# A change to a kernel

A Trainium2 kernel in raw Bass. Each change is traced through the code before it is run; then its result is given, and at the end why.

## The inputs

From the reference program:

~~~python
kernel_name = 'mk_adj_preln_d2_adj_128_8f1b4a'
~~~

The reference program's inputs, by name, type and shape:

~~~text
x: float32 [16, 1024, 128]
adj: float32 [1024, 1024]
L0_gnn_weight: float32 [128, 128]
L0_gnn_bias: float32 [128]
L1_gnn_w3_w: float32 [128, 256]
L1_gnn_w3_b: float32 [128]
L1_gnn_u3_w: float32 [128, 128]
L1_gnn_u3_b: float32 [128]
L1_gnn_w4_w: float32 [128, 256]
L1_gnn_w4_b: float32 [128]
L1_gnn_w5_w: float32 [128, 256]
L1_gnn_w5_b: float32 [128]
L1_gnn_u5_w: float32 [128, 128]
L1_gnn_u5_b: float32 [128]
~~~

## The kernel

This version passes the check below. Parts that the changes do not touch are left out, as marked.

~~~python
import concourse.bass as bass
from concourse import mybir
from contextlib import ExitStack
def gnn_kernel(nc, x, adj, w0, b0, w3, b3, u3, c3, w4, b4, w5, b5, u5, c5, out):
    F32 = mybir.dt.float32
    F16 = mybir.dt.float16
    I32 = mybir.dt.int32
    ACT = mybir.ActivationFunctionType
    ALU = mybir.AluOpType
    BATCHES, NODES, D = x.shape
    P = 128
    BLOCKS = NODES // P
    HALF = NODES // 2
    HB = BLOCKS // 2
    GROUPS = BATCHES // 4
    STEPS = 5
    END = STEPS - 1
    ROUNDS = 2 + 2 * STEPS
    EPS = 1e-5
    K_A0, K_S1, K_S2, K_A1, K_S3, K_B1, K_S4 = range(7)
    KS = 7
    STEP_ORDER = (K_A0, K_S1, K_S2, K_A1, K_S3, K_B1, K_S4)
    LAYER_ORDER = (K_A0, K_S1, K_S2, K_S3, K_A1, K_B1, K_S4)
    FIRST_ORDER = (K_A0, K_A1, K_S1, K_S2, K_S3, K_B1, K_S4)
    K_Y12 = KS
    DIRECT = ((0, K_A0, K_A1), (2, K_A0, K_A1), (3, K_Y12, K_S4), (1, K_Y12, K_S4))
    DIRECT_RANK = {0: 0, 2: 1, 3: 2, 1: 3}
    PLACE = {K_A0: 0, K_A1: 1, K_B1: 3, K_S2: 4, K_S4: 5, K_S3: 6, K_S1: 7}
    QUARTERS = (0, 3, 2, 1)
    POS = {0: 0, 3: 1, 2: 2, 1: 3}
    SIDES = (slice(0, 4, 3), slice(1, 3))
    SCALE16 = 1024.0
    TOP_EXP = 12
    M_SCALE = 2.0 ** -21
    M_EXP = 10 - 21
    EXP_UNIT = float(1 << 23)
    LEAST_EXP = 37.0
    NEWTON_STEPS = 3
    MOMENT_OPS = 6 + 4 * NEWTON_STEPS
    OPENING_OPS = 5 + 3 * NEWTON_STEPS
    RSQRT_GUESS = float(0x5F3759DF)
# ... lines 42 to 45 left out
    with ctx:
        def sb(name, shape, dt=F32):
            return ctx.enter_context(nc.sbuf_tensor(name, shape, dt))
        def two(name, shape, dt=F32):
            return [sb(f"{name}_{s}", shape, dt) for s in range(2)]
        def bank(name):
            return ctx.enter_context(nc.psum_tensor(name, [P, HALF], F32))
        def sem(name):
            return ctx.enter_context(nc.semaphore(name))
# ... lines 55 to 74 left out
        GATES, CAND = range(2)
# ... lines 76 to 81 left out
        BZ, BR, BV = range(3)
# ... lines 83 to 97 left out
        END_PLACE = ((0, 1, 2, 3), (0, 4, 2, 7))
        END_PARTS = ((slice(0, 2), slice(2, 4)), (slice(0, 8, 4), slice(2, 8, 5)))
# ... lines 100 to 120 left out
        ps_a, ps_b, ps_c = bank("ps_a"), bank("ps_b"), bank("ps_c")
        ps_u = [bank(f"ps_u{k}") for k in range(3)]
        ps_v = [bank(f"ps_v{k}") for k in range(2)]
        U_BANK = {0: ps_u[0], 3: ps_u[1], 2: ps_u[2], 1: ps_u[0]}
        V_BANK = {0: ps_v[0], 3: ps_v[1], 2: ps_v[0], 1: ps_v[1]}
        L_BANK = {0: ps_v[0], 3: ps_v[1], 2: ps_u[0], 1: ps_u[1]}
        END_BANK = {0: ps_u[0], 3: ps_u[1], 2: ps_u[2], 1: ps_a}
        ps_adj = ps_u + ps_v
        P_BANK = {K_A0: ps_a, K_S1: ps_c, K_S2: ps_a, K_A1: ps_b, K_S3: ps_a, K_B1: ps_a, K_S4: ps_c}
        OPENS = (K_A0, K_S1, K_A1)
        def direct_bank(g, q):
            return (ps_a, ps_b, ps_c)[(DIRECT_RANK[q] + g) % 3]
        w0_in = sem("w0_in")
        weights_in = sem("weights_in")
# ... lines 135 to 160 left out
        first_in = [[sem(f"first_in{s}{k}") for k in range(2)] for s in range(2)]
        prod_done = sem("prod_done")
        r_done = sem("r_done")
        z_done = sem("z_done")
# ... lines 165 to 174 left out
        evac_done = sem("evac_done")
# ... lines 176 to 187 left out
        m_lo_done = sem("m_lo_done")
# ... lines 189 to 206 left out
        def quarter(t, q):
            return t[:, HB * q:HB * (q + 1), :]
        def flat(t):
            return t.rearrange("p b d -> p (b d)")
        def rows(t, b0_, k0):
            return t[:, b0_:b0_ + HB, :].rearrange("p b (q k) -> p b q k", k=BLOCKS)[:, :, :, k0:k0 + HB]
        A11, A12 = rows(adj_in, 0, 0), rows(adj_in, 0, HB)
        A21, A22 = rows(adj_in, HB, 0), rows(adj_in, HB, HB)
        T_ROWS = {K_A0: A11, K_A1: A12, K_Y12: A21, K_S4: A22, K_S1: A11, K_S2: t2_rows, K_S3: A21, K_B1: A12}
        T_ORDER = (K_A0, K_A1, K_Y12, K_S4, K_S1, K_S2, K_S3, K_B1)
        def t_block(half, k):
            return y12[half] if k == K_Y12 else (t_hi, t_lo)[half][:, k, :, :]
        T_RANK = {k: n for n, k in enumerate(T_ORDER)}
        T_SUMMED = {K_S1: 1, K_S2: 2, K_S3: 3, K_B1: 4}
        def all_rounds(layer, step):
            layer(0, 0)
            layer(0, 1)
            for p in range(GROUPS):
                for t in range(END):
                    step(p, t, 0)
                    step(p, t, 1)
                if p + 1 < GROUPS:
                    layer(p + 1, 0)
                step(p, END, 0)
                if p + 1 < GROUPS:
                    layer(p + 1, 1)
                step(p, END, 1)
        def final(p):
            return p == GROUPS - 1
        def layer_before(p, t, slot):
            if slot == 0 and t == 0 and p == 0:
                return 0, 1
            if t == END and not final(p):
                return p + 1, slot
            return None
        def n_step(p, t, slot):
            return 2 * STEPS * p + 2 * t + slot
        def n_sum(p, t, slot):
            return 2 * END * p + 2 * t + slot
        def n_layer(p, slot):
            return 2 * p + slot
        def in_ny(p, slot):
            return slot == (0 if p > 0 else 1)
        def g_step(p, t, slot):
            return ROUNDS * p + 2 + 2 * t + slot + (slot + 1 if t == END and not final(p) else 0)
        def g_layer(p, slot):
            return slot if p == 0 else ROUNDS * (p - 1) + 10 + 2 * slot
        def made(g, k, order=STEP_ORDER):
            return KS * g + order.index(k) + 1
        def made_direct(g, q):
            return KS * (g + 1) if DIRECT_RANK[q] == 3 else KS * g + DIRECT_RANK[q] + 1
        def step_of(s):
            p, rest = divmod(s, 2 * STEPS)
            return p, rest // 2, rest % 2
        def order_of(p, t, slot):
            return FIRST_ORDER if p == 0 and t == 0 and slot == 0 else STEP_ORDER
        def sums_made(s):
            p, t, slot = step_of(s)
            return n_sum(p, t, slot) + 1 if t < END else 2 * END * (p + 1)
        def steps_ahead(p, t, slot, dt, to_slot):
            return t == dt and slot == to_slot and not final(p)
        def moments(e, p, layer, slot):
            n, op = n_layer(p, slot), moment_op[layer]
            c = MOMENT_OPS * n
            st, v, t, r, g = stats[slot], var_eps[slot], newton[slot], rstd[slot], gap[slot]
            def wait_apart(done):
                e.wait_ge(op, c + done)
                e.sem_inc(moment_asked, 1)
            e.wait_ge(stats_done[layer], n + 1)
            e.tensor_tensor(mean[slot][:, :], st[:, :, 1], st[:, :, 4], op=ALU.add)
            e.tensor_tensor(g[:, :], st[:, :, 1], st[:, :, 4], op=ALU.subtract)
            e.tensor_tensor(v[:, :], st[:, :, 2], st[:, :, 5], op=ALU.add).then_inc(op, 1)
            e.wait_ge(op, c + 1)
            e.tensor_tensor(g[:, :], g[:, :], g[:, :], op=ALU.mult)
# ... lines 281 to 331 left out
        def n_place_free(e, p, layer, slot, part):
            ks = ((K_A0, K_A1), (K_B1,), (K_S1, K_S2), (K_S3, K_S4))[part]
            if layer == 0 and slot == 1 and p > 0:
                e.wait_ge(prod_done, max(made(g_layer(p, 0), k, LAYER_ORDER) for k in ks))
            elif layer == 0 and p > 1:
                e.wait_ge(prod_done, KS * (g_step(p - 1, 0, 0) + 1))
                e.wait_ge(out_ready, 4 * (p - 1))
            elif layer == 0 and p > 0:
                e.wait_ge(prod_done, KS * (g_step(0, 0, 1) + 1))
                for k in range(2):
                    e.wait_ge(first_in[1][k], 4 * 16)
            elif layer == 1 and slot == 0 and p > 0:
                e.wait_ge(prod_done, max(made(g_layer(p, 1), k, LAYER_ORDER) for k in ks))
            elif layer == 1 and slot == 1 and p > 0:
                e.wait_ge(prod_done, max(made(g_step(p - 1, END, 1), k) for k in ks))
            elif layer == 1 and slot == 1:
                e.wait_ge(prod_done, KS * (g_layer(0, 1) + 1))
        block = ctx.enter_context(nc.Block())
        @block.sync
        def _(sp):
            def batches(p, slot):
                return slice(4 * p + 2 * slot, 4 * p + 2 * slot + 2)
            def load_x(p, slot):
                n = n_layer(p, slot)
                if n == 3:
                    sp.wait_ge(t_lo_done, (KS + 1) * HB)
                if n >= 4:
                    sp.wait_ge(stored[n % 4], 16 * (n // 4))
                sp.dma_start(xr[n % 4].rearrange("p (n b) d -> p n (b d)", n=2),
                             x_dram[:, batches(p, slot), :]).then_inc(x_loaded[n % 4], 16)
            def store(p, slot):
                n = n_layer(p, slot)
                sp.wait_ge(out_ready, 2 * n + 2)
                sp.dma_start(out_dram[:, batches(p, slot), :],
                             xr[n % 4].rearrange("p (n b) d -> p n (b d)", n=2)
                             ).then_inc(stored[n % 4], 16)
            def turn(p, t, slot, g):
                s, e = n_step(p, t, slot), n_sum(p, t, slot)
                if t == 0 and slot == 0:
                    for k in range(2):
                        sp.wait_ge(first_in[1][k], 4 * 16 * (p + 1))
                for k, hi_done, hi, lo_done, lo in (
                        (K_A0, (h16_hi_done, 2 * s + 1), h16_hi[slot][:, 0, :],
                         (h16_lo_done, 2 * s + 1), h16_lo[slot][:, 0, :]),
                        (K_S1, (s16_hi_done, 2 * e + 1), s16_hi[:, 0, :], (s16_lo_done, 2 * e + 1), s16_lo[:, 0, :]),
                        (K_S2, (s16_hi_done, 2 * e + 1), s16_hi[:, 1, :], (s16_lo_done, 2 * e + 1), s16_lo[:, 1, :]),
                        (K_A1, (h16_hi_done, 2 * s + 2), h16_hi[slot][:, 1, :],
                         (h16_lo_done, 2 * s + 2), h16_lo[slot][:, 1, :]),
                        (K_S3, (s16_hi_done, 2 * e + 2), s16_hi[:, 2, :], (s16_lo_done, 2 * e + 2), s16_lo[:, 2, :]),
                        (K_B1, (h16_hi_done, 2 * s + 1), h16_hi[slot][:, 3, :],
                         (h16_lo_done, 2 * s + 1), h16_lo[slot][:, 3, :]),
                        (K_S4, (s16_hi_done, 2 * e + 2), s16_hi[:, 3, :], (s16_lo_done, 2 * e + 2), s16_lo[:, 3, :])):
                    sp.wait_ge(prod_done, made(g, k))
                    sp.wait_ge(*hi_done)
                    sp.dma_start_transpose(nx_hi[:, PLACE[k], :, :], hi).then_inc(turned_hi[k], 16)
                    sp.wait_ge(*lo_done)
                    sp.dma_start_transpose(nx_lo[:, PLACE[k], :, :], lo).then_inc(turned_lo[k], 16)
            def turn_end(p, slot):
                s = n_step(p, END, slot)
                if slot == 0:
                    for k in (K_S1, K_S2, K_S3, K_S4):
                        sp.wait_ge(turned_hi[k], 16 * 2 * END * (p + 1))
                        sp.wait_ge(turned_lo[k], 16 * 2 * END * (p + 1))
                else:
                    for k in range(2):
                        sp.wait_ge(first_in[0][k], 4 * 16 * (p + 2))
                for q in QUARTERS:
                    done, place = 2 * s + 1 + POS[q] // 2, END_PLACE[slot][q]
                    if slot == 1 and q != 2:
                        sp.wait_ge(prod_done, made(g_step(p + 1, 0, 0), {0: K_A0, 3: K_S1, 1: K_S2}[q]))
                    sp.wait_ge(h16_hi_done, done)
                    sp.dma_start_transpose(n16_hi[slot][:, place, :, :], h16_hi[slot][:, q, :]
                                           ).then_inc(last_hi_in[q] if final(p) else end_hi_in[q // 2], 16)
                    sp.wait_ge(h16_lo_done, done)
                    sp.dma_start_transpose(n16_lo[slot][:, place, :, :], h16_lo[slot][:, q, :]
                                           ).then_inc(last_lo_in[q] if final(p) else end_lo_in[q // 2], 16)
            def turn_first(p, slot):
                n = n_layer(p, slot)
                if p > 0:
                    for k in range(2):
                        sp.wait_ge(end_hi_in[k], 2 * 16 * (n - 1))
                        sp.wait_ge(end_lo_in[k], 2 * 16 * (n - 1))
                for q in range(4):
                    for done, source, dest in ((n_hi_done[1], ny_hi if in_ny(p, slot) else nx_hi, h16_hi[slot]),
                                               (n_lo_done[1], ny_lo if in_ny(p, slot) else nx_lo, h16_lo[slot])):
                        sp.wait_ge(done, 4 * n + 1 + q // 2)
                        sp.dma_start_transpose(dest[:, q, :].rearrange("p (b n) -> p b n", b=HB),
                                               flat(source[:, q, :, :])).then_inc(first_in[slot][q // 2], 16)
            load_x(0, 0)
            for b in range(BLOCKS):
                sp.dma_start(adj_in[:, b, :], adj_dram[b, :, :]).then_inc(adj_in_done[b], 16)
            load_x(0, 1)
            def layer(p, slot):
                if p == 0 and slot == 1:
                    turn_first(0, 0)
                elif slot == 1:
                    turn_end(p - 1, 0)
            def step(p, t, slot):
                g = g_step(p, t, slot)
                if t == 0 and slot == 0 and p > 0:
                    store(p - 1, 0)
                    turn_end(p - 1, 1)
                if t == 0 and slot == 1:
                    turn_first(p, 1)
                if steps_ahead(p, t, slot, 1, 0):
                    load_x(p + 1, 0)
                if t == 2 and slot == 1 and p > 0:
                    store(p - 1, 1)
                if steps_ahead(p, t, slot, 2, 1):
                    load_x(p + 1, 1)
                if t == END and slot == 1:
                    if final(p):
                        turn_end(p, 0)
                    else:
                        turn_first(p + 1, 0)
                elif t == END:
                    turn(p, t - 1, 1, g)
                elif slot == 1:
                    turn(p, t, 0, g)
                elif t > 0:
                    turn(p, t - 1, 1, g)
            all_rounds(layer, step)
            n = n_layer(GROUPS - 1, 0)
            for k, batch in enumerate((1, 0)):
                sp.wait_ge(out_ready, 2 * n + 1 + k)
                sp.dma_start(out_dram[:, BATCHES - 4 + batch, :], xr[n % 4][:, BLOCKS * batch:BLOCKS * (batch + 1), :
                                                                            ].rearrange("p b d -> p (b d)")
                             ).then_inc(stored[n % 4], 16)
            n = n_layer(GROUPS - 1, 1)
            for q in QUARTERS:
                sp.wait_ge(out_ready, 2 * n + 1 + POS[q])
                sp.dma_start(out_dram[:, BATCHES - 2 + q // 2, (q % 2) * HB * D:(q % 2 + 1) * HB * D],
                             flat(quarter(xr[n % 4], q))).then_inc(stored[n % 4], 16)
            for k in range(4):
                sp.wait_ge(stored[k], 16 * (GROUPS // 2 + {n % 4: 3, (n - 1) % 4: 1}.get(k, 0)))
        @block.gpsimd
        def _(pool):
# ... lines 469 to 499 left out
            def bias_x(p, slot):
                n = n_layer(p, slot)
                pool.wait_ge(b0_in, 16)
                pool.wait_ge(y_ready[0], 4 * n + 4)
                pool.dma_start(xr[n % 4], b0_rows[:, :].unsqueeze(1).to_broadcast([P, 2 * BLOCKS, D]),
                               accum_op=ALU.add).then_inc(x_biased[slot], 16)
            def normalise_late(slot):
                n = n_layer(0, slot)
                pool.wait_ge(moment_op[1], MOMENT_OPS * (n + 1))
                pool.wait_ge(n_lo_done[slot], 8 - 4 * slot)
                for b in range(2 * HB, 4 * HB):
                    last = nc.gpsimd.tensor_scalar(ysc[:, b, :], xr[n][:, b, :], rstd[slot][:, b:b + 1],
                                                   shift[slot][:, b:b + 1], ALU.mult, ALU.add)
                last.then_inc(y_late_op, 1)
                pool.wait_ge(y_late_op, slot + 1)
                nc.gpsimd.tensor_scalar(ysc[:, 2 * HB:4 * HB, :], ysc[:, 2 * HB:4 * HB, :], 0.0, None, ALU.max
                                        ).then_inc(y_late_done, 1)
# ... lines 517 to 533 left out
        def _(pe):
# ... lines 535 to 549 left out
            def transpose_weights():
                pe.wait_ge(w_scaled, 1)
                pe.wait_ge(t_lo_done, HB * (T_RANK[K_S1] + 1))
                pe.wait_ge(m_lo_done, 3)
                for k in range(1, 6):
                    last = nc.tensor.transpose((ps_v[1], ps_c)[k // 5][:, (k - 1) % 4 * D:((k - 1) % 4 + 1) * D],
                                               w_raw[:, k, :], ident[:, :])
                last.then_inc(wT_done, 1)
            def block_product(k, a_hi, a_lo, js=range(HB)):
                opens, o = k in OPENS, P_BANK[k]
                for j in js:
                    for n, (a, b) in enumerate(((a_hi, t_hi), (a_hi, t_lo), (a_lo, t_hi))):
                        last = nc.tensor.matmul(o[:, :], a[:, PLACE[k], j, :], b[:, k, j, :],
                                                start=(opens and j == 0 and n == 0), stop=(j == HB - 1 and n == 2),
                                                skip_group_check=not opens)
                if js[-1] == HB - 1:
                    last.then_inc(prod_done, 1)
            def bank_free(g, k):
                if g == 2 and k in (K_A0, K_A1):
                    pe.wait_ge(m_lo_done, 4 * g - (1 if k == K_A0 else 0))
                elif k == K_A0 and g > 0:
                    pe.wait_ge(m_lo_done, 4 * (g - 1) + 1 + POS[2])
                elif k == K_S1 and g > 0:
                    pe.wait_ge(c_done, 3 * g)
                elif k == K_S2:
                    pe.wait_ge(evac_done, 3 * g + 1)
                elif k == K_S3:
                    pe.wait_ge(evac_done, 3 * g + 2)
                elif k == K_B1:
                    pe.wait_ge(evac_done, 3 * g + 3)
                elif k == K_S4:
                    pe.wait_ge(c_done, 3 * g + 2)
            def direct_product(g, q):
                o = direct_bank(g, q)
                if g == 0 and DIRECT_RANK[q] == 3:
                    pe.wait_ge(m_lo_done, 1)
                elif g == 1:
                    pe.wait_ge(m_lo_done, DIRECT_RANK[q] + 2)
                batch = q // 2
                for half, k in enumerate(DIRECT[DIRECT_RANK[q]][1:]):
                    pe.wait_ge(t_hi_done, HB * (T_RANK[k] + 1))
# ... lines 591 to 593 left out
                    for j in range(HB):
                        for n, (a, b) in enumerate(((ny_hi, 0), (ny_hi, 1), (ny_lo, 0))):
                            last = nc.tensor.matmul(o[:, :], a[:, 4 * g + q - q % 2 + half, j, :],
                                                    t_block(b, k)[:, j, :], start=(half == 0 and j == 0 and n == 0),
                                                    stop=(half == 1 and j == HB - 1 and n == 2))
                last.then_inc(prod_done, KS - 3 if DIRECT_RANK[q] == 3 else 1)
            def split_count(n, k):
                return 4 * n + {K_A0: 1, K_A1: 1, K_B1: 2, K_S1: 3, K_S2: 3, K_S3: 4, K_S4: 4}[k]
            def layer_product(p, slot, k, js=range(HB)):
                n = n_layer(p, slot)
                if js[0] == 0:
                    bank_free(g_layer(p, slot), k)
                    pe.wait_ge(n_hi_done[0], split_count(n, k))
                    pe.wait_ge(n_lo_done[0], split_count(n, k))
                block_product(k, ny_hi, ny_lo, js)
            def rest_of_layer(p, slot):
                layer_product(p, slot, K_S1)
                layer_product(p, slot, K_S2)
                layer_product(p, slot, K_A1, range(HB // 2))
                layer_product(p, slot, K_S3)
                layer_product(p, slot, K_A1, range(HB // 2, HB))
                layer_product(p, slot, K_B1)
                layer_product(p, slot, K_S4)
            def step_product(p, t, slot, k):
                bank_free(g_step(p, t, slot), k)
                if p == 0 and t == 0 and slot == 0:
                    pe.wait_ge(t_hi_done, HB * (T_RANK[k] + 1))
# ... lines 621 to 633 left out
            def product(bank_out, w, a_hi, a_lo, q, start=True, stop=True, reopen=False):
                nc.tensor.matmul(bank_out[:, :], w_hi[:, w, :], a_hi[:, q, :], start=start, stop=False,
                                 skip_group_check=reopen)
                nc.tensor.matmul(bank_out[:, :], w_hi[:, w, :], a_lo[:, q, :], start=False, stop=False,
                                 skip_group_check=reopen)
                return nc.tensor.matmul(bank_out[:, :], w_lo[:, w, :], a_hi[:, q, :], start=False, stop=stop,
                                        skip_group_check=reopen)
            def u_product(slot, q):
                product(U_BANK[q], UZR, h16_hi[slot], h16_lo[slot], q, stop=False)
            def r_product(g, q):
                pe.wait_ge(m_hi_done, 4 * g + POS[q] + 1)
                pe.wait_ge(m_lo_done, 4 * g + POS[q] + 1)
                product(U_BANK[q], WR, m_hi, m_lo, q, start=False).then_inc(r_done, 1)
            def z_product(s, q):
                pe.wait_ge(r_ready, 4 * s + POS[q] + 1)
                product(U_BANK[q], WZR, m_hi, m_lo, q, start=False, reopen=True).then_inc(z_done, 1)
            def v_product(s, q):
                if 4 * s + POS[q] >= 2:
                    pe.wait_ge(cand_ready, 4 * s + POS[q] - 1)
                product(V_BANK[q], WV, m_hi, m_lo, q, stop=False)
                pe.wait_ge(rh_hi_done, 4 * s + POS[q] + 1)
                pe.wait_ge(rh_lo_done, 4 * s + POS[q] + 1)
                product(V_BANK[q], UV, rh_hi, rh_lo, q, start=False).then_inc(v_done, 1)
            def layer_out(p, slot, q):
                g, n = g_layer(p, slot), n_layer(p, slot)
                pe.wait_ge(m_hi_done, 4 * g + (DIRECT_RANK if p == 0 else POS)[q] + 1)
                pe.wait_ge(m_lo_done, 4 * g + (DIRECT_RANK if p == 0 else POS)[q] + 1)
                for k in range(HB):
                    c = slice(k * P, (k + 1) * P)
                    out_block = L_BANK[q][:, k * D:(k + 1) * D]
                    nc.tensor.matmul(out_block, m_hi[:, q, c], w_hi[:, L0, :], start=True, stop=False)
                    nc.tensor.matmul(out_block, m_hi[:, q, c], w_lo[:, L0, :], start=False, stop=False)
                    last = nc.tensor.matmul(out_block, m_lo[:, q, c], w_hi[:, L0, :], start=False, stop=True)
                last.then_inc(l0_done, 1)
            def layer(p, slot):
                if p == 0 and slot == 0:
                    transpose_rows(K_A0)
                    transpose_rows(K_A1, range(1))
                    pe.wait_ge(top_op, 4)
                    nc.tensor.matmul(ps_c[:, 0:2 * P], ones[:, :], top_diag[:, :, :].rearrange("p k n -> p (k n)"),
                                     start=True, stop=True).then_inc(top_spread, 1)
                    transpose_rows(K_A1, range(1, HB))
                    direct_product(0, 0)
                    transpose_rows(K_Y12)
# ... lines 678 to 680 left out
                    direct_product(0, 3)
                    transpose_rows(K_S1)
                    direct_product(0, 1)
                    transpose_rows(K_S2)
                    transpose_weights()
                elif p == 0:
                    direct_product(1, 0)
                    pe.wait_ge(w_hi_done, 2)
                    pe.wait_ge(w_lo_done, 2)
                    pe.wait_ge(t_hi_done, HB * (T_RANK[K_S2] + 1))
                    pe.wait_ge(t_lo_done, HB * (T_RANK[K_S2] + 1))
                    for q in QUARTERS:
                        layer_out(0, 0, q)
# ... lines 694 to 703 left out
                else:
                    s = n_step(p - 1, END, 0) if slot == 1 else n_step(p - 1, END - 1, 1)
                    layer_product(p, slot, K_A0)
                    v_product(s, 2)
                    v_product(s, 1)
                    rest_of_layer(p, slot)
            def step(p, t, slot):
                g, s, before = g_step(p, t, slot), n_step(p, t, slot), layer_before(p, t, slot)
                step_product(p, t, slot, K_A0)
                if before is None:
                    v_product(s - 1, 2)
                    v_product(s - 1, 1)
                else:
# ... lines 717 to 719 left out
                    for q in QUARTERS[3:] if p == 0 and t == 0 else QUARTERS:
                        layer_out(*before, q)
                if order_of(p, t, slot) == FIRST_ORDER:
                    step_product(p, t, slot, K_A1)
                    step_product(p, t, slot, K_S1)
                    step_product(p, t, slot, K_S2)
                else:
                    step_product(p, t, slot, K_S1)
                    step_product(p, t, slot, K_S2)
                    step_product(p, t, slot, K_A1)
                step_product(p, t, slot, K_S3)
                if t == 0:
# ... lines 732 to 762 left out
            def turn_kept(q):
                pe.wait_ge(kept_done, POS[q] + 1)
                for k in range(HB):
                    c = slice(k * P, (k + 1) * P)
                    nc.tensor.matmul(END_BANK[q][:, c], h[1][:, q, c], minus_ident, start=(k == 0), stop=True,
                                     skip_group_check=(k > 0))
            def turn_moved(q):
                pe.wait_ge(moved_done, POS[q] + 1)
                for k in range(HB):
                    c = slice(k * P, (k + 1) * P)
                    last = nc.tensor.matmul(END_BANK[q][:, c], cand[:, q, c], ident[:, :], start=False,
                                            stop=True, skip_group_check=True)
                last.then_inc(end_done, 1)
            def turn_state(q):
                pe.wait_ge(last_h_done, POS[q] + 1)
                for k in range(HB):
                    c = slice(k * P, (k + 1) * P)
                    last = nc.tensor.transpose(END_BANK[q][:, c], cand[:, q, c], ident[:, :])
                last.then_inc(end_done, 1)
# ... lines 782 to 788 left out
        def _(act):
# ... lines 790 to 800 left out
            def round_rows(k, js=range(HB)):
                for j in js:
                    unit = HB * T_RANK[k] + j
                    act.wait_ge(adjT_done, unit + 1)
                    nc.scalar.activation(t_block(0, k)[:, :, j * P:(j + 1) * P],
                                         ps_adj[unit % len(ps_adj)][:, :].rearrange("p (i q) -> p i q", q=P),
                                         ACT.Identity, scale=top_scale[:, 0:1]).then_inc(t_hi_done, 1)
            def round_weights():
                act.wait_ge(w0_in, 16)
                nc.scalar.activation(w_hi[:, L0, :], w_raw[:, L0, :], ACT.Identity, scale=top_scale[:, 1:2]
                                     ).then_inc(w_hi_done, 1)
            def round_turned_weights():
                act.wait_ge(wT_done, 1)
                nc.scalar.activation(w_hi[:, 1:5, :].rearrange("p k d -> p (k d)"), ps_v[1][:, :], ACT.Copy)
                nc.scalar.activation(w_hi[:, 5, :], ps_c[:, 0:D], ACT.Copy).then_inc(w_hi_done, 1)
            def ysc_free(p, layer, slot):
                if layer == 0 and slot == 0 and p > 0:
                    act.wait_ge(n_lo_done[1], 4 * n_layer(p - 1, 1) + 4)
                elif layer == 0 and slot == 1:
                    act.wait_ge(n_lo_done[0], 4 * n_layer(p, 0) + 4)
                elif layer == 1 and slot == 0:
                    act.wait_ge(n_lo_done[0], 4 * n_layer(p, 1) + 4)
                elif layer == 1 and slot == 1:
                    act.wait_ge(n_lo_done[1], 4 * n_layer(p, 0) + 4)
            def normalise(p, layer, slot, quarters=range(4)):
                n = n_layer(p, slot)
                act.wait_ge(moment_op[layer], MOMENT_OPS * (n + 1))
                if quarters[0] == 0:
                    ysc_free(p, layer, slot)
                source = xr[n % 4]
                for q in quarters:
                    for b in range(HB * q, HB * (q + 1)):
                        last = nc.scalar.activation(ysc[:, b, :], source[:, b, :], ACT.Relu,
                                                    bias=shift[slot][:, b:b + 1], scale=rstd[slot][:, b:b + 1])
                    last.then_inc(y_ready[layer], 3 if p == 0 and layer == 1 and q == 1 else 1)
            def round_n(p, layer, slot, part):
                n, dest = n_layer(p, slot), nx_hi if layer == 1 and not in_ny(p, slot) else ny_hi
                rows4 = ysc[:, :, :].rearrange("p (q b) d -> p q (b d)", q=4)
                dest8 = dest[:, :, :, :].rearrange("p k b d -> p k (b d)")
                if part < 2:
                    act.wait_ge(y_ready[layer], 4 * n + 2 * part + 2)
                else:
                    act.wait_ge(n_sum_done[layer], 4 * n + part + 1)
                if p == 0 and layer == 1 and part == 1:
                    act.wait_ge(y_late_done, slot + 1)
                n_place_free(act, p, layer, slot, part)
                at = ((slice(0, 2), slice(0, 2)), (slice(3, 4), slice(3, 4)) if layer == 0 else
                      (slice(2, 4), slice(2, 4)), (slice(0, 4, 3), slice(4, 8, 3)), (slice(1, 3), slice(5, 7)))[part]
                if layer == 0 and p == 0:
                    at = (slice(2 * part, 2 * part + 2), slice(4 * slot + 2 * part, 4 * slot + 2 * part + 2))
                nc.scalar.activation(dest8[:, at[1], :], rows4[:, at[0], :], ACT.Copy
                                     ).then_inc(n_hi_done[layer], 2 if layer == 0 and p == 0 else 1)
            def round_h(s, slot, side):
                act.wait_ge(h_ready, 2 * s + side + 1)
                nc.scalar.activation(h16_hi[slot][:, SIDES[side], :], h[slot][:, SIDES[side], :], ACT.Copy
                                     ).then_inc(h16_hi_done, 1)
            def round_s(p, t, slot, part):
                e = n_sum(p, t, slot)
                act.wait_ge(s_done, 4 * e + 2 * part + 2)
                for k in ((K_S1, K_S2), (K_S3, K_S4))[part]:
                    if e > 0:
                        act.wait_ge(turned_hi[k], 16 * e)
                if p > 0 and t == 0 and slot == 0:
                    act.wait_ge(out_ready, 4 * p - 2)
                nc.scalar.activation(s16_hi[:, 2 * part:2 * part + 2, :], state_sum[:, 2 * part:2 * part + 2, :],
                                     ACT.Copy).then_inc(s16_hi_done, 1)
            def evacuate(g, s, n, order=STEP_ORDER):
                k, q = ((K_A0, 0), (K_S2, 1), (K_S3, 3))[n]
                act.wait_ge(prod_done, made(g, k, order))
                if s > 0:
                    act.wait_ge(h_ready, 2 * (s - 1) + 1 + POS[q] // 2)
                if g > 2:
                    act.wait_ge(m_lo_done, 4 * (g - 1) + POS[q] + 1)
                nc.scalar.activation(m_sum[:, q, :], ps_a[:, :], ACT.Copy).then_inc(evac_done, 1)
            def round_m(g, q, order=STEP_ORDER):
                if g < 2:
                    if g == 1:
                        act.wait_ge(l0_done, POS[q] + 1)
                    act.wait_ge(prod_done, made_direct(g, q))
                    source = direct_bank(g, q)[:, :]
                elif q == 2:
                    act.wait_ge(prod_done, made(g, K_B1, order))
                    source = ps_a[:, :]
                else:
# ... lines 885 to 887 left out
            def candidate(s, q):
                act.wait_ge(v_done, 4 * s + POS[q] + 1)
                nc.scalar.activation(cand[:, q, :], V_BANK[q][:, :], ACT.Tanh,
                                     bias=bias[:, BV:BV + 1], scale=w_inv[:, CAND:CAND + 1]).then_inc(cand_ready, 1)
            def sigmoid_r(s, q):
                act.wait_ge(r_done, 4 * s + POS[q] + 1)
                nc.scalar.activation(rh[:, q, :], U_BANK[q][:, :], ACT.Sigmoid, bias=bias[:, BR:BR + 1],
                                     scale=w_inv[:, GATES:GATES + 1]).then_inc(r_ready, 1)
            def sigmoid_z(s, q):
                act.wait_ge(z_done, 4 * s + POS[q] + 1)
                if q == 0 and s > 0:
                    act.wait_ge(zdiff_done, 2 * s)
                    act.wait_ge(s16_lo_done, 2 * sums_made(s - 1))
                nc.scalar.activation(z[:, q, :], U_BANK[q][:, :], ACT.Sigmoid, bias=bias[:, BZ:BZ + 1],
                                     scale=w_inv[:, GATES:GATES + 1]).then_inc(z_ready, 1)
            def round_rh(s, q):
                act.wait_ge(rh_done, 4 * s + POS[q] + 1)
                nc.scalar.activation(rh_hi[:, q, :], rh[:, q, :], ACT.Copy).then_inc(rh_hi_done, 1)
            def layer(p, slot):
                g = g_layer(p, slot)
                if p == 0 and slot == 0:
                    normalise(0, 0, 0)
                    act.wait_ge(top_ready, 1)
                    round_rows(K_A0)
                    round_n(0, 0, 0, 0)
                    round_rows(K_A1)
                    round_n(0, 0, 0, 1)
                    round_rows(K_Y12)
# ... lines 916 to 920 left out
                    round_n(0, 0, 1, 0)
                    round_rows(K_S1)
                    normalise(0, 0, 1, range(2, 4))
                    round_m(g, 3)
                    round_n(0, 0, 1, 1)
                    round_m(g, 1)
                    round_rows(K_S2)
                    round_turned_weights()
                    act.wait_ge(bias_done, 1)
                elif p == 0:
                    round_m(g, 0)
                    round_m(g, 2)
# ... lines 933 to 940 left out
                else:
# ... lines 942 to 947 left out
                    candidate(s, 1)
                    evacuate(g, s + 1, 0, LAYER_ORDER)
                    round_h(s, other, 0)
                    evacuate(g, s + 1, 1, LAYER_ORDER)
                    round_h(s, other, 1)
                    if slot == 0:
                        normalise(p, 0, 1, range(1))
                    evacuate(g, s + 1, 2, LAYER_ORDER)
                    round_m(g, 0, LAYER_ORDER)
                    round_m(g, 3, LAYER_ORDER)
# ... lines 958 to 967 left out
            def step(p, t, slot):
                g, s, before = g_step(p, t, slot), n_step(p, t, slot), layer_before(p, t, slot)
                first0, first1 = t == 0 and slot == 0, t == 0 and slot == 1
                if before is None:
                    before_t = t if slot == 1 else (t - 1) % STEPS
                    before_p = p if s % (2 * STEPS) > 0 else p - 1
                    sums = before_t < END
                    candidate(s - 1, 3)
                    if steps_ahead(p, t, slot, 2, 1):
                        normalise(p + 1, 0, 0, range(1))
                    if steps_ahead(p, t, slot, 3, 0):
                        normalise(p + 1, 0, 0, range(2, 3))
                    if first0:
                        normalise(p, 1, 1, range(2))
                    if first1:
                        round_n(p, 1, 1, 3)
                    candidate(s - 1, 2)
                    candidate(s - 1, 1)
                    evacuate(g, s, 0)
                    round_h(s - 1, 1 - slot, 0)
                    if steps_ahead(p, t, slot, 2, 1):
                        normalise(p + 1, 0, 0, range(1, 2))
                    if steps_ahead(p, t, slot, 3, 0):
                        normalise(p + 1, 0, 0, range(3, 4))
                    if first0:
                        normalise(p, 1, 1, range(2, 3))
                    round_h(s - 1, 1 - slot, 1)
                    evacuate(g, s, 1)
                    if sums:
                        round_s(before_p, before_t, 1 - slot, 0)
                        round_s(before_p, before_t, 1 - slot, 1)
                    if first0:
                        round_n(p, 1, 1, 0)
                        normalise(p, 1, 1, range(3, 4))
                        round_n(p, 1, 1, 1)
                else:
                    if t == 0:
                        round_n(p, 1, 0, 3)
                    if t == END and slot == 0:
                        normalise(p + 1, 0, 1, range(2, 4))
                    if t == END and slot == 1:
                        round_n(p + 1, 1, 0, 0)
                        normalise(p + 1, 1, 0, range(2, 4))
                    evacuate(g, s, 0, order_of(p, t, slot))
                    if t == END and slot == 0:
                        round_n(p + 1, 0, 1, 0)
                        round_n(p + 1, 0, 1, 1)
                    if t == END and slot == 1:
                        round_n(p + 1, 1, 0, 1)
                    evacuate(g, s, 1, order_of(p, t, slot))
                    if t == 0:
                        round_m(g, 0)
                evacuate(g, s, 2, order_of(p, t, slot))
                if p > 0 or not first0:
                    round_m(g, 0)
# ... lines 1023 to 1066 left out
        def _(dve):
            def block_top(b):
                dve.wait_ge(adj_in_done[b], 16)
                last = nc.vector.tensor_reduce(block_max[:, b:b + 1], adj_in[:, b, :], axis=mybir.AxisListType.X,
                                               op=ALU.max, apply_absolute_value=True)
                if b == BLOCKS - 1:
                    last.then_inc(top_op, 1)
# ... lines 1074 to 1100 left out
            def sum_rows(k):
                if k == K_S1:
                    dve.wait_ge(adjT_done, HB)
                    nc.vector.tensor_sub(A11, A21, A11).then_inc(t_sum_done, 1)
                elif k == K_S2:
                    dve.wait_ge(t_sum_done, 1)
                    nc.vector.tensor_sub(t2_rows, A22, A11).then_inc(t_sum_done, 1)
                elif k == K_S3:
                    dve.wait_ge(adjT_done, 3 * HB)
                    nc.vector.tensor_sub(A21, A22, A21).then_inc(t_sum_done, 1)
# ... lines 1111 to 1114 left out
            def rest_rows(k, js=range(HB)):
                for j in js:
                    unit = HB * T_RANK[k] + j
                    dve.wait_ge(t_hi_done, unit + 1)
                    hi, lo = (t_block(half, k)[:, :, j * P:(j + 1) * P] for half in range(2))
                    nc.vector.scalar_tensor_tensor(
                        out=lo, in0=ps_adj[unit % len(ps_adj)][:, :].rearrange("p (i q) -> p i q", q=P),
                        scalar=top_scale[:, 0:1], in1=hi, op0=ALU.mult, op1=ALU.subtract
                        ).then_inc(t_lo_done, 1)
            def sum_weights():
                dve.wait_ge(weights_in, 5 * 16)
                nc.vector.tensor_add(w_raw[:, WZR:WV + 1, :], w_in[:, 0:6:2, :], w_in[:, 1:6:2, :]
                                     ).then_inc(w_sum, 1)
                dve.wait_ge(w_sum, 1)
                nc.vector.tensor_sub(w_raw[:, WZR, :], w_raw[:, WZR, :], w_raw[:, WR, :]).then_inc(w_sum, 1)
                dve.wait_ge(w_sum, 2)
                nc.vector.tensor_reduce(w_max[:, :], w_raw[:, WZR:UV + 1, :], axis=mybir.AxisListType.X, op=ALU.max,
                                        apply_absolute_value=True).then_inc(w_maxed, 1)
            def sum_biases():
                dve.wait_ge(biases_in, 5 * 16)
                nc.vector.tensor_add(bias[:, BZ:BZ + 1], bias_in[:, 0:1], bias_in[:, 1:2])
                nc.vector.tensor_add(bias[:, BR:BR + 1], bias_in[:, 2:3], bias_in[:, 1:2])
                nc.vector.tensor_add(bias[:, BV:BV + 1], bias_in[:, 3:4], bias_in[:, 4:5]).then_inc(bias_done, 1)
            def rest_weights():
                dve.wait_ge(w_hi_done, 1)
                nc.vector.scalar_tensor_tensor(out=w_lo[:, L0, :], in0=w_raw[:, L0, :], scalar=top_scale[:, 1:2],
                                               in1=w_hi[:, L0, :], op0=ALU.mult, op1=ALU.subtract
                                               ).then_inc(w_lo_done, 1)
            def rest_turned_weights():
                dve.wait_ge(w_hi_done, 2)
                nc.vector.tensor_sub(w_lo[:, 1:5, :].rearrange("p k d -> p (k d)"), ps_v[1][:, :],
                                     w_hi[:, 1:5, :].rearrange("p k d -> p (k d)"))
                nc.vector.tensor_sub(w_lo[:, 5, :], ps_c[:, 0:D], w_hi[:, 5, :]).then_inc(w_lo_done, 1)
            def statistics0(p, slot):
                n = n_layer(p, slot)
                source = xr[n % 4]
                dve.wait_ge(x_loaded[n % 4], 16 * (n // 4 + 1))
                for b in range(2 * BLOCKS):
                    last = nc.vector.bn_stats(stats[slot][:, b, :], source[:, b, :])
                last.then_inc(stats_done[0], 1)
# ... lines 1155 to 1158 left out
                def quarter_stats(q):
                    dve.wait_ge(x1_ready, 4 * n + POS[q] + 1)
                    for b in range(HB * q, HB * (q + 1)):
                        last = nc.vector.bn_stats(stats[slot][:, b, :], x1[:, b, :])
                    if POS[q] == 3:
                        last.then_inc(stats_done[1], 1)
# ... lines 1165 to 1199 left out
            def first_h(p, slot, parts=range(2)):
                for k in parts:
                    part = (slice(None), slice(2 * k, 2 * k + 2), slice(None))
                    dve.wait_ge(first_in[slot][k], 4 * 16 * (p + 1))
                    nc.vector.tensor_add(h[slot][part], h16_hi[slot][part], h16_lo[slot][part]
                                         ).then_inc(h_first_done, 1)
            def sum_m(g, q, order=STEP_ORDER):
                k, bank_in, evac = {0: (K_A1, ps_b, 1), 3: (K_S3, ps_c, 3), 1: (K_S4, ps_c, 2)}[q]
                dve.wait_ge(evac_done, 3 * g + evac)
                dve.wait_ge(prod_done, made(g, k, order))
                nc.vector.tensor_add(m_sum[:, q, :], bank_in[:, :], m_sum[:, q, :]).then_inc(c_done, 1)
            def rest_m(g, q):
                dve.wait_ge(m_hi_done, 4 * g + (DIRECT_RANK if g < 2 else POS)[q] + 1)
                source = ps_a[:, :] if q == 2 else m_sum[:, q, :]
                if g < 2:
                    source = direct_bank(g, q)[:, :]
                nc.vector.scalar_tensor_tensor(out=m_lo[:, q, :], in0=source, scalar=M_SCALE, in1=m_hi[:, q, :],
                                               op0=ALU.mult, op1=ALU.subtract).then_inc(m_lo_done, 1)
            def new_state(s, slot, side):
                part = (slice(None), SIDES[side], slice(None))
                dve.wait_ge(cand_ready, 4 * s + 2 * side + 2)
                nc.vector.scalar_tensor_tensor(out=cand[part], in0=cand[part], scalar=SCALE16, in1=h[slot][part],
                                               op0=ALU.mult, op1=ALU.subtract).then_inc(diff_done, 1)
                dve.wait_ge(z_ready, 4 * s + 2 * side + 2)
                dve.wait_ge(diff_done, 2 * s + side + 1)
                nc.vector.tensor_mul(cand[part], cand[part], z[part]).then_inc(zdiff_done, 1)
                dve.wait_ge(zdiff_done, 2 * s + side + 1)
                nc.vector.tensor_add(h[slot][part], h[slot][part], cand[part]).then_inc(h_ready, 1)
            def rest_h16(s, slot, side):
                part = (slice(None), SIDES[side], slice(None))
                dve.wait_ge(h16_hi_done, 2 * s + side + 1)
                nc.vector.tensor_sub(h16_lo[slot][part], h[slot][part], h16_hi[slot][part]).then_inc(h16_lo_done, 1)
# ... lines 1232 to 1245 left out
            def rest_s(e, part):
                two_of = (slice(None), slice(2 * part, 2 * part + 2), slice(None))
                dve.wait_ge(s16_hi_done, 2 * e + part + 1)
                for k in ((K_S1, K_S2), (K_S3, K_S4))[part]:
                    if e > 0:
                        dve.wait_ge(turned_lo[k], 16 * e)
                nc.vector.tensor_sub(s16_lo[two_of], state_sum[two_of], s16_hi[two_of]).then_inc(s16_lo_done, 1)
            def times_h(s, slot, q):
                dve.wait_ge(r_ready, 4 * s + POS[q] + 1)
                nc.vector.tensor_mul(rh[:, q, :], rh[:, q, :], h[slot][:, q, :]).then_inc(rh_done, 1)
            def rest_rh(s, q):
                dve.wait_ge(rh_hi_done, 4 * s + POS[q] + 1)
                nc.vector.tensor_sub(rh_lo[:, q, :], rh[:, q, :], rh_hi[:, q, :]).then_inc(rh_lo_done, 1)
            def output(p, slot, high, batch):
                n = n_layer(p, slot)
                x1 = xr[n % 4][:, BLOCKS * batch:BLOCKS * (batch + 1), :].rearrange("p (q b) d -> p q (b d)", q=2)
                part = (n16_hi if high else n16_lo)[slot][:, END_PARTS[slot][batch], :, :].rearrange("p q b d -> p q (b d)")
                dve.wait_ge((end_hi_in if high else end_lo_in)[batch], 2 * 16 * (n + 1))
                if high:
                    dve.wait_ge(out_lo_ready, 2 * n + batch + 1)
                nc.vector.scalar_tensor_tensor(out=x1, in0=part, scalar=1.0 / SCALE16, in1=x1, op0=ALU.mult,
                                               op1=ALU.add).then_inc(out_ready if high else out_lo_ready, 1)
# ... lines 1268 to 1280 left out
            def keep(s, q):
                dve.wait_ge(z_ready, 4 * s + POS[q] + 1)
                nc.vector.scalar_tensor_tensor(out=h[1][:, q, :], in0=z[:, q, :], scalar=1.0, in1=h[1][:, q, :],
                                               op0=ALU.subtract, op1=ALU.mult).then_inc(kept_done, 1)
            def move(s, q):
                dve.wait_ge(cand_ready, 4 * s + POS[q] + 1)
                nc.vector.scalar_tensor_tensor(out=cand[:, q, :], in0=cand[:, q, :], scalar=SCALE16, in1=z[:, q, :],
                                               op0=ALU.mult, op1=ALU.mult).then_inc(moved_done, 1)
            def last_h(q):
                dve.wait_ge(kept_done, POS[q] + 1)
                dve.wait_ge(moved_done, POS[q] + 1)
                nc.vector.tensor_sub(cand[:, q, :], cand[:, q, :], h[1][:, q, :]).then_inc(last_h_done, 1)
# ... lines 1293 to 1509 left out
_INS = ["x", "adj", "L0_gnn_weight", "L0_gnn_bias", "L1_gnn_w3_w", "L1_gnn_w3_b", "L1_gnn_u3_w", "L1_gnn_u3_b",
        "L1_gnn_w4_w", "L1_gnn_w4_b", "L1_gnn_w5_w", "L1_gnn_w5_b", "L1_gnn_u5_w", "L1_gnn_u5_b"]
def kernel(**inputs):
# ... lines 1513 to 1518 left out
    for name in _INS:
        a = _np.ascontiguousarray(inputs[name])
        arrays[f"in_{name}_dram"] = a
        args.append(nc.dram_tensor(f"in_{name}_dram", a.shape, _mybir.dt.from_np(a.dtype), kind="ExternalInput").ap())
    shape = inputs["x"].shape
    args.append(nc.dram_tensor("out_0_dram", shape, _mybir.dt.float32, kind="ExternalOutput").ap())
# ... lines 1525 to 1528 left out
~~~

## The check

Each version is built for the chip and then run in the instruction-level simulator with its race detector on. The run must end, and the outputs must be finite and agree with the reference within bounds. A version can fail by a data race, a semaphore race, a deadlock, NaN or inf, wrong values, a read of memory that it has not written, or a refusal by the build. The simulator fills memory that was never written with NaN and refuses most reads of bytes that still belong to an earlier tile. The race detector takes semaphore waits and drains, with what follows from them, as order. Queue order serves between TensorE's matmuls and transposes, except in the row-tile case below; on another engine it does not order a compute instruction's write after an earlier compute instruction's read, whatever the distance. It also counts as data races, when nothing orders them, two engines on one PSUM bank and 32-partition quadrant, reads included; two matmuls from different row tiles of one tiling mode into one bank and quadrant; and two Pool instructions in which different Q7 cores both read or both write the same 16 partitions, the cores being counted from each operand's start partition. A wait on an engine's compute instruction covers its earlier compute instructions. Most reads of SBUF or PSUM bytes last written under another tensor's name are refused, padding included.

## Change 1, to the kernel above

~~~diff
--- before.py
+++ after.py
@@ -259,7 +259,7 @@
             p, rest = divmod(s, 2 * STEPS)
             return p, rest // 2, rest % 2
         def order_of(p, t, slot):
-            return FIRST_ORDER if p == 0 and t == 0 and slot == 0 else STEP_ORDER
+            return FIRST_ORDER if t == 0 else STEP_ORDER
         def sums_made(s):
             p, t, slot = step_of(s)
             return n_sum(p, t, slot) + 1 if t < END else 2 * END * (p + 1)
@@ -365,7 +365,7 @@
                 sp.dma_start(out_dram[:, batches(p, slot), :],
                              xr[n % 4].rearrange("p (n b) d -> p n (b d)", n=2)
                              ).then_inc(stored[n % 4], 16)
-            def turn(p, t, slot, g):
+            def turn(p, t, slot, g, order=STEP_ORDER):
                 s, e = n_step(p, t, slot), n_sum(p, t, slot)
                 if t == 0 and slot == 0:
                     for k in range(2):
@@ -381,7 +381,7 @@
                         (K_B1, (h16_hi_done, 2 * s + 1), h16_hi[slot][:, 3, :],
                          (h16_lo_done, 2 * s + 1), h16_lo[slot][:, 3, :]),
                         (K_S4, (s16_hi_done, 2 * e + 2), s16_hi[:, 3, :], (s16_lo_done, 2 * e + 2), s16_lo[:, 3, :])):
-                    sp.wait_ge(prod_done, made(g, k))
+                    sp.wait_ge(prod_done, made(g, k, order))
                     sp.wait_ge(*hi_done)
                     sp.dma_start_transpose(nx_hi[:, PLACE[k], :, :], hi).then_inc(turned_hi[k], 16)
                     sp.wait_ge(*lo_done)
@@ -398,7 +398,8 @@
                 for q in QUARTERS:
                     done, place = 2 * s + 1 + POS[q] // 2, END_PLACE[slot][q]
                     if slot == 1 and q != 2:
-                        sp.wait_ge(prod_done, made(g_step(p + 1, 0, 0), {0: K_A0, 3: K_S1, 1: K_S2}[q]))
+                        sp.wait_ge(prod_done, made(g_step(p + 1, 0, 0), {0: K_A0, 3: K_S1, 1: K_S2}[q],
+                                                    FIRST_ORDER))
                     sp.wait_ge(h16_hi_done, done)
                     sp.dma_start_transpose(n16_hi[slot][:, place, :, :], h16_hi[slot][:, q, :]
                                            ).then_inc(last_hi_in[q] if final(p) else end_hi_in[q // 2], 16)
@@ -447,7 +448,7 @@
                 elif t == END:
                     turn(p, t - 1, 1, g)
                 elif slot == 1:
-                    turn(p, t, 0, g)
+                    turn(p, t, 0, g, order_of(p, t, slot))
                 elif t > 0:
                     turn(p, t - 1, 1, g)
             all_rounds(layer, step)
@@ -569,7 +570,7 @@
                     pe.wait_ge(m_lo_done, 4 * g - (1 if k == K_A0 else 0))
                 elif k == K_A0 and g > 0:
                     pe.wait_ge(m_lo_done, 4 * (g - 1) + 1 + POS[2])
-                elif k == K_S1 and g > 0:
+                elif k in (K_S1, K_A1) and g > 0:
                     pe.wait_ge(c_done, 3 * g)
                 elif k == K_S2:
                     pe.wait_ge(evac_done, 3 * g + 1)
@@ -983,7 +984,7 @@
                         round_n(p, 1, 1, 3)
                     candidate(s - 1, 2)
                     candidate(s - 1, 1)
-                    evacuate(g, s, 0)
+                    evacuate(g, s, 0, order_of(p, t, slot))
                     round_h(s - 1, 1 - slot, 0)
                     if steps_ahead(p, t, slot, 2, 1):
                         normalise(p + 1, 0, 0, range(1, 2))
@@ -992,7 +993,7 @@
                     if first0:
                         normalise(p, 1, 1, range(2, 3))
                     round_h(s - 1, 1 - slot, 1)
-                    evacuate(g, s, 1)
+                    evacuate(g, s, 1, order_of(p, t, slot))
                     if sums:
                         round_s(before_p, before_t, 1 - slot, 0)
                         round_s(before_p, before_t, 1 - slot, 1)
~~~

### Trace

1. Hunks in order.
   - `order_of`: FIRST_ORDER for every t == 0 round, not only (0,0,0). This moves the PE issue order and `prod_done` meanings.
   - `turn`: new `order` argument, default STEP_ORDER.
   - `turn`: its `prod_done` wait uses `order`; this guards writes to `nx_hi`/`nx_lo`.
   - `turn_end`: the slot 1 waits on round g_step(p+1,0,0) use FIRST_ORDER; they guard `n16_hi[1]`/`n16_lo[1]`.
   - SP `step`: slot 1 passes `order_of(p, t, slot)`.
   - `bank_free`: K_A1 also waits `c_done` at 3 * g; bank `ps_b`.
   - ACT `step`: evacuations 0 and 1 in the `before is None` branch use `order_of`; bank `ps_a`, `m_sum`, `evac_done`.

2. Counts. STEP_ORDER puts A0,S1,S2,A1,S3,B1,S4 at 1..7. FIRST_ORDER puts A0,A1,S1,S2,S3,B1,S4 at 1..7. Only three move: A1 from 4 to 2, S1 from 2 to 3, S2 from 3 to 4. A stale STEP wait is therefore too early for S1 and S2, and merely late for A1. The danger lies in unconverted waits on S1 or S2 in a t == 0 round.

3. Which rounds change? With p=0: g_step(0,0,1)=3. With p=1: g_step(1,0,0)=ROUNDS+2=14 and g=15. Round 2 already had FIRST_ORDER. The PE `step` branches on `order_of(p, t, slot) == FIRST_ORDER`, so issue order and counts both follow one function. PE increments `prod_done` once per block product, and the increments come from one engine's matmuls in program order; the Trainium skill's TensorE page says matmuls complete in program order. No different increment can meet a given count.

4. SP `turn`. It is called at (p,0,1) with g = g_step(p,0,1): order_of gives FIRST_ORDER. For p=1, g=15, the list waits for A0 at 106, S1 at 108, S2 at 109, A1 at 107, S3 at 110, B1 at 111 and S4 at 112. For p > 0, slot 1 is in `nx` (`in_ny(1,1)` is False), so place 7 is overwritten only after S1 has read it, and place 4 only after S2. The other calls are `turn(p, t - 1, 1, g)` with t > 0 and the END call, whose rounds keep STEP_ORDER. Middle trip t=2, slot 1: order_of returns STEP_ORDER. All right on first, middle and last trips.

5. Can `turn` overwrite `nx` while the first transposes still read it? `turn` with t == 0 and slot == 0 waits `first_in[1][k]` at 4*16*(p+1), and SP issues `turn_first(p, 1)` before it. These waits do not depend on the product order.

6. SP `turn_end(p, 1)`, called in step (p+1,0,0). END_PLACE[1] gives q0 place 0, q3 place 7, q2 place 2, q1 place 4. PLACE says 0 is A0, 7 is S1 and 4 is S2. For round 14 the waits become 99, 101 and 102, exactly the positions of A0, S1 and S2. Place 2 belongs to no product; its transpose reader is covered by `first_in[0][k]` at 4*16*(p+2). The old counts 100 and 101 would have been one short; the fourth hunk closes that.

7. `n_place_free` has prod_done waits without FIRST_ORDER. Layer 0, slot 1 and layer 1, slot 0 use layer rounds and LAYER_ORDER. Layer 0, slot 0 uses KS * (g_step(...) + 1), a whole round, indifferent to order. Layer 1, slot 1 uses g_step(p-1, END, 1), a STEP_ORDER round. None touches a changed round's inner count.

8. Bank `ps_b`. A1 opens it with start set, now before S1. Formerly S1's wait on `c_done` covered it. Who last reads `ps_b`? `sum_m(g, 0)`, which increments `c_done`, three increments per round. At g=3, A1 waits 9; at g=14 it waits 42, so the previous round's `sum_m` of all three kinds has completed. At g=2 the first branch waits `m_lo_done` 8, as before. Does the wait starve anything? S1 waited for the same value right after A0 and the v products, and those still precede A1, so no new edge reaches back. In layers A1 comes after S1 with the same 3g met already.

9. Banks `ps_a` and `ps_c`. S2 still waits evac_done 3g+1, S3 waits 3g+2, B1 3g+3 and S4 c_done 3g+2. `evacuate(g, s, 0, ...)` waits A0 at count 1 and `evacuate(g, s, 1, ...)` waits S2 at count 4. At g=15 that is 109, the end of S2. With count 108 ACT would have read `ps_a` while PE wrote it; the last hunk converts it. Evacuation 2 already passes `order_of`, and S3 is 5 in both orders. The layer branch keeps LAYER_ORDER.

10. Does A1 running during evacuation 0 collide? PE writes `ps_b` while ACT reads `ps_a`: different banks. `sum_m` on DVE reads `ps_b` only after A1, and the next `ps_b` opener waits on `c_done`.

11. `sum_m` and `round_m` with the default order. The DVE `step` call is left out. If it uses STEP_ORDER for q 0, the wait is KS*g+4, past A1's real 2; if it uses order_of, it is 2. Both are safe. S3, S4 and B1 have equal positions, so q 3, q 1 and `round_m`'s q == 2 branch agree too.

12. Could that late wait deadlock? It then asks for S2 done. S2 needs evac 3g+1 and its operands; in STEP_ORDER the same sum_m waited for A1, behind S2, so DVE already stood behind every one of those events. ACT's evacuation 1 now also stands behind A1. A1's bank condition equals S1's, and its operand in a t == 0 round is place 1, written together with place 0 by `round_n` part 0, the same part A0 needs. No later part is requested earlier.

13. Lines 621 to 633 (`step_product` operand waits) and 732 to 762 (rest of PE `step`) are left out, and nothing printed makes them depend on A1 following S2. K_S1 and K_S2 keep their relative order, and so do S3, B1 and S4.

14. Values: A1 is alone in `ps_b`, while A0, S2, S3 and B1 accumulate in `ps_a` in unchanged order. S1 opens `ps_c` and S4 adds later. The sums are the same.

15. Weighing: no fault is found. The riskiest new access is A1's opening write to `ps_b` ahead of S1, closed by `elif k in (K_S1, K_A1) and g > 0: pe.wait_ge(c_done, 3 * g)`; next is the evacuation of `ps_a` after S2, closed by `evacuate(g, s, 1, order_of(p, t, slot))`. The forecast is a pass, with the unprinted step lines as the remaining doubt.

Verdict before the run: it passes the check (chance of passing: 90 in 100).

### Result

The version passed the check.

## Why change 1 passed

A near version failed with a data race:

~~~text
PsumBankConflict: PSUM bank conflict (core 0): Activation READ(ps_a) and the earlier PE WRITE(ps_a) both use PSUM bank 0, partitions 0-31, and nothing orders them: the earlier instruction is PE instruction #614 and engine Activation is only synchronized with PE instructions through #602.
Prior Instruction I-3134 :  PE Matmult out=[dt.float32@ps_a_set:[[512, 128], [1, 512]]] in=[dt.float16@t_hi_set+5632:[[14336, 128], [1, 512]], dt.float16@ny_lo_set+2432:[[4096, 128], [1, 128]]] start_tensor_calc=False stop_tensor_calc=True tile_size=(128, 128) tile_position=(0, 0)  update:S[prod_done]++1
[cut]
~~~

From that version to this one:

~~~diff
--- before.py
+++ after.py
@@ -985,5 +985,5 @@
                     candidate(s - 1, 2)
                     candidate(s - 1, 1)
-                    evacuate(g, s, 0)
+                    evacuate(g, s, 0, order_of(p, t, slot))
                     round_h(s - 1, 1 - slot, 0)
                     if steps_ahead(p, t, slot, 2, 1):
@@ -994,5 +994,5 @@
                         normalise(p, 1, 1, range(2, 3))
                     round_h(s - 1, 1 - slot, 1)
-                    evacuate(g, s, 1)
+                    evacuate(g, s, 1, order_of(p, t, slot))
                     if sums:
                         round_s(before_p, before_t, 1 - slot, 0)
~~~

The easiest break is the second evacuation of `ps_a`. In a t == 0 round, K_S2 now finishes at position 4 instead of 3, and position 3 belongs to K_S1. `evacuate(g, s, 1, order_of(p, t, slot))` makes `made(g, k, order)` ask for 4.

The near version had `evacuate(g, s, 1)`. Its default STEP_ORDER asks for 3, so ACT could copy `ps_a` with K_S2 unfinished. The message fits. The prior matmul reads `t_hi_set+5632` (2·2048 + 3·512, block K_S2, j = 3) and `ny_lo_set+2432` (4·512 + 3·128, place 4, j = 3). It is #614, while ACT is synchronized only through #602. The 12 matmuls between are one product, so ACT had waited for K_S1.

The `ny` operand fits round g = 3 of slot 1, likely the first one met: count 24 was asked where 25 is needed. The other differing line, `evacuate(g, s, 0, ...)`, is inert because K_A0 is position 1 in both orders.

The deciding rule is in the check's text and the message: two engines on one PSUM bank and quadrant need an order. The PSUM page of the Trainium skill also gives such a collision as a hardware error. `bank_free` for K_A1 keeps `ps_b` safe through `c_done`.

The trace in hindsight. The forecast was right. Step 9 decided it: its 108 against 109 at g = 15 is the same one-product gap that the near run shows, likely at g = 3 as 24 against 25. Step 15 ranks the `ps_b` opening first and this evacuation second; the near run shows the second to be a real hazard, while removal of the `ps_b` wait was not run. Steps 11, 12 and 13 rested partly on left-out lines, namely the DVE `step` calls and parts of the PE `step` and `step_product`. The pass settles for the checker that these calls neither race nor deadlock. Step 6 also leaned on the unprinted placement of `n16_hi`.

To carry over. When a change reorders products counted by one cumulative semaphore, recompute every consumer's count, default arguments included; those whose product moved later now wait too early, and those whose position is unchanged, with the same products before it, are inert.
